# Group-norm preactivation, binarised 3x3 convolution with sign weights, scaled residual add

A Trainium2 kernel in raw Bass, and a series of changes to it. Each change is traced through the code, then its result is given.

The kernel first builds sign weights: the sync queue streams eight loads of `z_sb` and `m_sb` through `ZR` = 3 slots, TensorE forms weighted sums and sums of squares in PSUM, and ScalarE and VectorE turn them into `w_sign`, which TensorE transposes and packs in PSUM, two output halves to a value, for ScalarE and VectorE to copy into `wts`. Images then pass in triples through twelve `x_sb` slots: ScalarE and VectorE take statistics, GpSimd and VectorE form group means and variances, and ScalarE writes the normalised signs. TensorE convolves each triple as numbered tiles over five PSUM banks, ScalarE takes a `fraction` of a partial sum, and VectorE splits the packed sum into `whole` and `low`. VectorE then adds the scaled result to `x_sb` in place, and the sync queue stores it and reloads the slot. Counting semaphores order everything; tile numbers index `first_done`, `part_done`, `rest_done`, `whole_done` and `low_done`.

## The inputs

The reference program's inputs, by name, type and shape:

~~~text
x: float32 [64, 256, 28, 28]
L0_conv_M: float32 [256, 256, 3, 3]
L0_conv_Z: float32 [8, 256, 256, 3, 3]
L0_conv_alpha: float32 [256, 1, 1]
L0_conv_rv: float32 [1, 8]
~~~

## The kernel

This version passes the check below. Parts that the changes do not touch are left out, as marked.

~~~python
from contextlib import ExitStack
import concourse.bass as bass
from concourse import mybir
P = 128
ALU = mybir.AluOpType
ACT = mybir.ActivationFunctionType
BF16 = mybir.dt.bfloat16
F32 = mybir.dt.float32
F32R = mybir.dt.float32r
I32 = mybir.dt.int32
I16 = mybir.dt.int16
U16 = mybir.dt.uint16
GROUPS = 32
GN_EPS = 1e-5
Z_SCALE = 100.0
PACK = 4095
FRACTION = 65536.0
TRI = 3
BODY = 4
TOP_ROWS = 17
SPLIT = 14
STAT_LEAD = 2
OWN_SLOTS = 4
ZR = 3
MR = 2
QR = 4
ACT_DRAWS = 3
def conv_preact(nc, x, M, Z, alpha, rv, out):
    N, C, H, W = x.shape
    K, CO, CI, KH, KW = Z.shape
    HALVES = C // P
    assert H == W and HALVES == 2 and CO == C and CI == C and KH == 3 and KW == 3
    TRIPLES = N // TRI
    BODIES = TRIPLES // BODY
    assert N % TRI == 1 and TRIPLES % BODY == 1 and BODIES > 3 and BODY % 2 == 0
    assert SPLIT * P < PACK / 2 and 9 * C - SPLIT * P < PACK / 2 and 9 * C * (PACK + 1) < 2 ** 24
    PIX = H * W
    HALF_PIX = PIX // 2
    PITCH = W + 1
    SPAN = H * PITCH
    TILES = TRI + 2
    TOP_PIX = TOP_ROWS * PITCH - 1
    MIDDLE = TOP_ROWS * PITCH
    REST = SPAN - 1 - MIDDLE
    HALF_SPAN = SPAN // 2
    SIDE_PIX = (REST // 2 + 1, REST // 2 - 1)
    assert REST % 4 == 2 and HALF_SPAN % PITCH == 0 and TOP_PIX % 2 == 0 and TRI * SIDE_PIX[0] <= 512 and TOP_PIX <= 512
    SLOTS = TRI * BODY
    SIGNS = (H + 2) * PITCH + 2
    TAPS = KH * KW
    CB = 32
    CW = CB * TAPS
    UNITS = HALVES * CI // CB
    LOADS = UNITS // 2
    PARTS = P // CB
    GROUP_UNITS = UNITS // HALVES
    CPG = C // GROUPS
    BLOCK = 32
    assert BLOCK % CPG == 0 and TRI * 4 <= BLOCK
    BUILD_AT = GROUP_UNITS // 2
    TAP_ROUNDS = 3
    QUAD = 32
    ROW_ORDER = (1, 0, 2)
    KQ = P // QUAD
    assert K // KQ == 2 and TAPS == 9
    CONST_STEPS = 2 * 4 + 3 + 1 + 1 + KQ
    DONE_EARLY = UNITS - 2
    PRODUCTS = HALVES * TAPS
    Z_FLOATS = ZR * K * 2 * CW
    X_FLOATS = max(SLOTS * HALVES * PIX, OWN_SLOTS * HALVES * PIX + Z_FLOATS)
# ... lines 71 to 75 left out
    with ExitStack() as ctx:
        def sb(name, shape, dt):
            return ctx.enter_context(nc.sbuf_tensor(name, shape, dt))
        def psum(name, shape, dt):
            return ctx.enter_context(nc.psum_tensor(name, shape, dt))
        def sem(name):
            return ctx.enter_context(nc.semaphore(name))
# ... lines 83 to 109 left out
        x_sb = x_flat[:, 0:SLOTS * HALVES * PIX].rearrange("p (s h f) -> p s h f", h=HALVES, f=PIX)
        z_sb = x_flat[:, OWN_SLOTS * HALVES * PIX:OWN_SLOTS * HALVES * PIX + Z_FLOATS].rearrange(
            "p (r q j f) -> p r q j f", r=ZR, q=K // KQ, j=KQ)
        z_sq = whole[:].bitcast(F32).rearrange("p r t f -> p (r t f)")[:, 0:2 * K * CW].rearrange(
            "p (k f) -> p k f", k=K)
        low_flat = low[:].rearrange("p r t f -> p (r t f)")
        inv = low_flat[:, 0:QR * CW].rearrange("p (r f) -> p r f", r=QR)
        w = low_flat[:, QR * CW:2 * QR * CW].rearrange("p (r f) -> p r f", r=QR)
        w_sign = low_flat[:, 2 * QR * CW:2 * QR * CW + HALVES * PARTS * CW].bitcast(BF16).rearrange(
            "p (c h f) -> p c h f", c=HALVES, h=HALVES)
        conv_ps = [psum(f"conv_ps{i}", [P, 512], F32) for i in range(TILES)]
        wt_ps = [psum(f"wt_ps{i}", [P, 512], F32) for i in range(3)]
        q_ps = [conv_ps[2], conv_ps[3], conv_ps[4], wt_ps[0]]
        a_ps = wt_ps[1:3]
        taps_ps = [conv_ps[1], conv_ps[1], conv_ps[1], conv_ps[2], conv_ps[3], wt_ps[1]]
        rv_loaded = sem("rv_loaded")
        alpha_loaded = sem("alpha_loaded")
        part_loaded = [[sem(f"part_loaded{p}_{i}") for i in range(ZR)] for p in range(K // KQ)]
        last_unit_loaded = sem("last_unit_loaded")
        x_loaded = [sem(f"x_loaded{i}") for i in range(SLOTS)]
        stored = [sem(f"stored{i}") for i in range(SLOTS)]
        const_step = sem("const_step")
        borders_zero = sem("borders_zero")
        mix_step = sem("mix_step")
        z_squares_done = sem("z_squares_done")
        dve_squares_done = sem("dve_squares_done")
        m_squares_done = sem("m_squares_done")
        q_done = sem("q_done")
# ... lines 138 to 143 left out
        taps_done = sem("taps_done")
        act_wts_done = sem("act_wts_done")
        dve_wts_done = sem("dve_wts_done")
        act_sums_done = sem("act_sums_done")
# ... lines 148 to 154 left out
        shift_done = sem("shift_done")
        signs_done = sem("signs_done")
        first_done = sem("first_done")
        rest_done = sem("rest_done")
        part_done = sem("part_done")
        whole_done = sem("whole_done")
        low_done = sem("low_done")
        out_done = sem("out_done")
        rows_done = sem("rows_done")
        def loaded(c, p, u=0):
            if c == LOADS - 1 and p == 1 and u == 1:
                return last_unit_loaded, 16 * KQ
            return part_loaded[p][c % ZR], 16 * (KQ + 1 - p) * (c // ZR + 1)
        def part_number(c, p, u=0):
            return 2 * c + p + 1 + (u if c == LOADS - 1 and p == 1 else 0)
        ALONE = (0, 1, 5)
        def alone(n):
            return len([i for i in ALONE if i < n]) if isinstance(n, int) else len(ALONE)
        def need(eng, s, value):
            if not (isinstance(value, int) and value <= 0):
                eng.wait_ge(s, value)
        def bodies(eng, body):
            body(0, BODY, True, False)
            with eng.Fori(1, BODIES - 1, 1) as r:
                body(r, BODY, False, False)
            body(BODIES - 1, BODY, False, True)
        def width(t, last):
            return 1 if last and t == BODY + 1 else 0 if last and t > BODY + 1 else TRI
        def slot_of(t, j):
            return (TRI * t + j) % SLOTS
        def laps(t, j):
            return (TRI * t + j) // SLOTS
        def columns(b):
            return TOP_PIX if b < TRI else TRI * SIDE_PIX[b - TRI] if b < TILES else HALF_SPAN
        END, ONE = BODY, BODY + 1
        FIRST = tuple(TILES + i for i in range(2 * TRI))
        LAST = tuple((END, b) for b in FIRST) + ((ONE, TILES), (ONE, TILES + 1))
        BEFORE = (TRIPLES - 1) * TRI * HALVES
        def first_tile(k):
            return 0 if isinstance(k, int) and k <= 0 else k * TILES + 1
        LAST_TILE = first_tile(TRIPLES - 1)
        def bank(b):
            return (b + 1) % TILES
        def tile_ahead(t, i, first):
            return FIRST[-1 - i] if first and t == 1 else TILES - 1 - i
        def flat_tile(v, b):
            return v if b < TRI or b >= TILES else v.rearrange("p (j f) -> p j f", j=TRI)
        def image_tile(v, b, skip=0, drop=0):
# ... lines 203 to 207 left out
            start = MIDDLE + (0, SIDE_PIX[0])[b - TRI]
            return v[:, :, start + skip:start + SIDE_PIX[b - TRI] - drop]
        def sums_of_tile(b, at, skip, drop):
            if b < TRI or b >= TILES:
                return conv_ps[at][:, skip:columns(b) - drop]
            v = conv_ps[at][:, 0:columns(b)].rearrange("p (j f) -> p j f", j=TRI)
            return v[:, :, skip:SIDE_PIX[b - TRI] - drop]
        block = ctx.enter_context(nc.Block())
        @block.sync
        def _(sp):
            def load_weights(c):
                b, h = divmod(c, HALVES)
                need(sp, q_done, 2 * (c - ZR + 1))
                need(sp, z_squares_done, 2 * (c - ZR + 1))
                need(sp, dve_squares_done, 2 * (c - ZR + 1))
                need(sp, m_squares_done, c - ZR + 1)
                cols = slice(b * 2 * CW, (b + 1) * 2 * CW)
                for kq in range(K // KQ):
                    if c == LOADS - 1 and kq == 1:
                        for u in range(2):
                            for j in range(KQ):
                                sp.dma_start(z_sb[:, c % ZR, kq, j, u * CW:(u + 1) * CW],
                                             z_v[kq, h, :, :, j, (2 * b + u) * CW:(2 * b + u + 1) * CW]
                                             ).then_inc(last_unit_loaded if u == 1 else part_loaded[kq][c % ZR], 16)
                        break
                    for j in range(KQ):
                        sp.dma_start(z_sb[:, c % ZR, kq, j], z_v[kq, h, :, :, j, cols]
                                     ).then_inc(part_loaded[kq][c % ZR], 16)
                    if kq == 0:
                        sp.dma_start(m_sb[:, c % ZR], m_v[h * P:(h + 1) * P, cols]
                                     ).then_inc(part_loaded[kq][c % ZR], 16)
            def load(r, t, j, first):
                if not (first and laps(t, j) == 0):
                    sp.wait_ge(stored[slot_of(t, j)], (r + laps(t, j)) * 16)
                sp.dma_start(x_sb[:, slot_of(t, j)], x_v[r * SLOTS + TRI * t + j]).then_inc(x_loaded[slot_of(t, j)], 16)
            def store(r, t, j):
                sp.wait_ge(out_done, (r * SLOTS + TRI * t + j + 1) * HALVES)
                sp.dma_start(out_v[r * SLOTS + TRI * t + j], x_sb[:, slot_of(t, j)]).then_inc(stored[slot_of(t, j)], 16)
            for c in range(LOADS):
                load_weights(c)
                if c == 1:
                    load(0, 0, 0, True)
            for i in range(1, SLOTS):
                if i == OWN_SLOTS:
                    sp.wait_ge(q_done, UNITS)
                    sp.wait_ge(z_squares_done, part_number(LOADS - 1, 1, 1))
                    sp.wait_ge(dve_squares_done, part_number(LOADS - 1, 1, 1))
                load(0, i // TRI, i % TRI, True)
                if i == TRI:
                    for h in range(HALVES):
                        sp.dma_start(alpha_sb[:, h:h + 1], alpha_v[h]).then_inc(alpha_loaded, 16)
            def body(r, count, first, last):
                for t in range(count):
                    store(r, t, 0)
                    store(r, t, 1)
                    if width(t + BODY, last) > 0:
                        load(r, t + BODY, 0, first)
                    store(r, t, 2)
                    for j in range(1, width(t + BODY, last)):
                        load(r, t + BODY, j, first)
            bodies(sp, body)
            def store_rows(t, j, r0, r1):
                n = (BODIES - 1) * SLOTS + TRI * t + j
                sp.dma_start(out_v[n][:, :, r0 * W:r1 * W],
                             x_sb[:, slot_of(t, j), :, r0 * W:r1 * W]).then_inc(stored[slot_of(t, j)], 16)
            for j in range(TRI):
                sp.wait_ge(out_done, BEFORE + (j + 1) * HALVES)
                store_rows(END, j, 0, H)
            sp.wait_ge(rows_done, HALVES)
            store_rows(ONE, 0, 0, H // 2)
            sp.wait_ge(out_done, N * HALVES)
            store_rows(ONE, 0, H // 2, H)
            for n in range(SLOTS):
                sp.wait_ge(stored[n], 16 * (len(range(n, N, SLOTS)) + (1 if n == slot_of(ONE, 0) else 0)))
        @block.tensor
        def _(pe):
            def q_sums(c, p):
                for u in range(2):
                    unit, cols = 2 * c + u, slice(u * CW, (u + 1) * CW)
                    pe.wait_ge(*loaded(c, p, u))
                    if p == 0:
                        need(pe, w_done, unit - 3)
                    for j in range(KQ):
                        mm = pe.matmul(q_ps[unit % 4][j * QUAD:(j + 1) * QUAD, 0:CW], mix[:, p],
                                       z_sb[:, c % ZR, p, j, cols], start=p == 0, stop=p == 1)
                    if p == 1:
                        mm.then_inc(q_done, 1)
                if p == 0:
                    for u in range(2):
                        for j in range(KQ):
                            pe.matmul(q_ps[(2 * c + u) % 4][j * QUAD:(j + 1) * QUAD, 0:CW],
                                      one[:, j * QUAD:(j + 1) * QUAD], m_sb[:, c % ZR, u * CW:(u + 1) * CW],
                                      start=False, stop=False)
            def a_sums(c, p):
                for u in range(2):
                    unit = 2 * c + u
                    pe.wait_ge(z_squares_done, part_number(c, p, u))
                    pe.wait_ge(dve_squares_done, part_number(c, p, u))
                    if p == 0:
                        need(pe, a_full, unit - 1)
                    for j in range(KQ):
                        mm = pe.matmul(a_ps[u][j * QUAD:(j + 1) * QUAD, 0:CW], hundredth[:],
                                       z_sq[:, p * KQ + j, u * CW:(u + 1) * CW], start=p == 0, stop=p == 1)
                    if p == 1:
                        mm.then_inc(a_done, 1)
                    elif u == 1:
                        mm.then_inc(a_first_done, 1)
            def pack(n, h):
                ch, g = divmod(n, TAP_ROUNDS)
                v = w_sign[:, ch, h].rearrange("p (i t) -> p t i", t=TAPS)
                for t in range(KW):
                    tap = ROW_ORDER[g] * KW + t
                    o = taps_ps[n][:, t * P:(t + 1) * P]
                    if h == 0:
                        pe.matmul(o, v[:, tap, :], ident[:, 0], start=t == 0, stop=False, skip_group_check=True)
                    else:
                        pe.matmul(o, v[:, tap, :], ident[:, 1], start=False, stop=False, skip_group_check=True)
                        mm = pe.matmul(o, v[:, tap, :], ident[:, 2], start=False, stop=True, skip_group_check=True)
                if h == 1:
                    mm.then_inc(taps_done, 1)
            def pack_early(n):
                pe.wait_ge(w_sign_done, GROUP_UNITS)
                if n == 1:
                    pe.wait_ge(dve_wts_done, 1)
                if n == 2:
                    pe.wait_ge(act_wts_done, 1)
                pack(n, 0)
                pack(n, 1)
            def products(t, b, at, n0, n1):
                for n in range(n0, n1):
                    ch, place = divmod(n, TAPS)
                    row, kw = divmod(place, KW)
                    kh = ROW_ORDER[row]
                    skip = W if kh == 0 and (b < TRI or b >= TILES and (b - TILES) % 2 == 0) else 0
                    drop = W if kh == KH - 1 and (b == TRI + 1 or b >= TILES and (b - TILES) % 2 == 1) else 0
                    shift_by = kh * PITCH + kw
                    e = image_tile(signs[:, t % 2 * TRI:(t % 2 + 1) * TRI, ch, shift_by:shift_by + SPAN], b, skip,
                                   drop)
                    mm = pe.matmul(sums_of_tile(b, at, skip, drop), wts[:, ch, kh * KW + kw], e, start=n == 0,
                                   stop=n == PRODUCTS - 1, skip_group_check=True)
                return mm
            def first_products(t, b, at, images, number, begun=0):
                need(pe, low_done, number - TILES + 1)
                if begun < TAPS:
                    pe.wait_ge(signs_done, images * HALVES - 1)
                    products(t, b, at, begun, TAPS)
                pe.wait_ge(signs_done, images * HALVES)
                products(t, b, at, TAPS, SPLIT).then_inc(first_done, 1)
            def rest_products(t, b, at, number):
                pe.wait_ge(part_done, number + 1)
                products(t, b, at, SPLIT, PRODUCTS).then_inc(rest_done, 1)
            pe.wait_ge(const_step, CONST_STEPS)
            pe.wait_ge(mix_step, K)
            for c in range(LOADS):
                q_sums(c, 0)
                a_sums(c, 0)
                q_sums(c, 1)
                a_sums(c, 1)
                if BUILD_AT <= c < BUILD_AT + TAP_ROUNDS:
                    pack_early(c - BUILD_AT)
            pe.wait_ge(act_wts_done, 1)
            pe.wait_ge(dve_wts_done, 2)
            pe.wait_ge(signs_done, 1)
            products(0, FIRST[0], 0, 0, TAPS)
            pe.wait_ge(w_done, DONE_EARLY)
            pe.wait_ge(w_sign_done, DONE_EARLY)
            pack(TAP_ROUNDS, 0)
            pack(TAP_ROUNDS + 1, 0)
            pe.wait_ge(a_full, UNITS - 1)
            pack(TAP_ROUNDS + 2, 0)
            pe.wait_ge(w_sign_done, UNITS)
            for n in range(TAP_ROUNDS, HALVES * TAP_ROUNDS):
                pack(n, 1)
            products(0, FIRST[1], 1, 0, TAPS)
            def first_triple():
                pe.wait_ge(act_wts_done, 3)
                first_products(0, FIRST[0], 0, 1, 0, TAPS)
                first_products(0, FIRST[1], 1, 1, 1, TAPS)
                pe.wait_ge(act_wts_done, 4)
                rest_products(0, FIRST[0], 0, 0)
                rest_products(0, FIRST[1], 1, 1)
                for i in range(2, 2 * TRI):
                    first_products(0, FIRST[i], i % TILES, i // 2 + 1, i)
                    if i > 2:
                        rest_products(0, FIRST[i - 1], (i - 1) % TILES, i - 1)
            def body(r, count, first, last):
                for t in range(count):
                    k = r * BODY + t
                    if first and t == 0:
                        first_triple()
                        continue
                    for b in range(TILES):
                        number = first_tile(k) + b
                        first_products(t, b, bank(b), k * TRI + min(b + 1, TRI), number)
                        if b == 0:
                            rest_products(t - 1, tile_ahead(t, 0, first), bank(TILES - 1), number - 1)
                        else:
                            rest_products(t, b - 1, bank(b - 1), number - 1)
            bodies(pe, body)
            for i, (t, b) in enumerate(LAST):
                images = N if t == ONE else N - TRI + (b - TILES) // 2
                first_products(t, b, bank(i), images, LAST_TILE + i)
                t, b = LAST[i - 1] if i > 0 else (END - 1, TILES - 1)
                rest_products(t, b, bank(i - 1), LAST_TILE + i - 1)
            rest_products(ONE, TILES + 1, bank(len(LAST) - 1), LAST_TILE + len(LAST) - 1)
        @block.scalar
        def _(act):
            act.dma_start(rv_sb[:], rv.to_broadcast([P, K])).then_inc(rv_loaded, 16)
            def part_squares(c, p, c0=0, c1=2 * CW):
                act.wait_ge(*loaded(c, p, c0 // CW))
                if p == 0:
                    need(act, a_first_done, c)
                else:
                    need(act, a_done, 2 * c)
                nc.scalar.activation(z_sq[:, p * KQ:p * KQ + ACT_DRAWS, c0:c1], z_sb[:, c % ZR, p, 0:ACT_DRAWS, c0:c1],
                                     ACT.Square).then_inc(z_squares_done, 1)
            def unit_inv(c):
                act.wait_ge(a_full, c + 1)
                need(act, w_done, c - QR + 1)
                nc.scalar.activation(inv[:, c % QR], m_sq[:, c // 2 % MR, c % 2 * CW:(c % 2 + 1) * CW],
                                     ACT.Abs_reciprocal_sqrt).then_inc(inv_done, 1)
            def unit_sign(c):
                act.wait_ge(w_done, c + 1)
                b, h = divmod(c // 2, HALVES)
                ch, slot = divmod(b * 2 + c % 2, PARTS)
                nc.scalar.activation(w_sign[:, ch, h, slot * CW:(slot + 1) * CW], w[:, c % QR],
                                     ACT.Sign).then_inc(w_sign_done, 1)
            def copy_taps(n):
                ch, g = divmod(n, TAP_ROUNDS)
                act.wait_ge(taps_done, n + 1)
                nt = TAPS // TAP_ROUNDS
                g = ROW_ORDER[g]
                nc.scalar.activation(wts[:, ch, g * nt:(g + 1) * nt].rearrange("p t o -> p (t o)"),
                                     taps_ps[n][:, 0:nt * P], ACT.Copy).then_inc(act_wts_done, 1)
            def sums(r, t, j, block=None):
                block = t % BODY if block is None else block
                act.wait_ge(x_loaded[slot_of(t, j)], (r + laps(t, j) + 1) * 16)
                n = r * SLOTS + TRI * t + j
                need(act, act_sums_done, (n - alone(n)) * 2)
                x0 = x_sb[:, slot_of(t, j), 0]
                nc.scalar.activation(unread[:, 0], x0, ACT.Copy, scale=1.0 / PIX,
                                     accum_out=chan[:, block, j, 0:1]).then_inc(act_sums_done, 1)
                nc.scalar.activation(unread[:, 1], x0, ACT.Square, scale=1.0 / W,
                                     accum_out=chan[:, block, j, 1:2]).then_inc(act_sums_done, 1)
            def deviation(g, t, j0, j1):
                act.wait_ge(var_done, g + 1)
                nc.scalar.activation(rstd[:, t % BODY, j0:j1], var_eps[:, t % BODY, j0:j1],
                                     ACT.Abs_reciprocal_sqrt).then_inc(rstd_done, 1)
            def half_signs(k, g, t, j, h):
                act.wait_ge(shift_done, g + 1)
                need(act, rest_done, first_tile(k - 1))
                o = signs[:, t % 2 * TRI + j, h, PITCH:(H + 1) * PITCH].rearrange(
                    "p (a b) -> p a b", b=PITCH)[:, :, 1:W + 1]
                nc.scalar.activation(o, x_sb[:, slot_of(t, j), h].rearrange("p (a b) -> p a b", b=W), ACT.Sign,
                                     bias=shift[:, t % BODY, j, h:h + 1],
                                     scale=rstd[:, t % BODY, j, h:h + 1]).then_inc(signs_done, 1)
            def image_signs(k, g, t, j):
                for h in range(HALVES):
                    half_signs(k, g, t, j, h)
            def fraction(b, at, number):
                act.wait_ge(first_done, number + 1)
                need(act, whole_done, number - TILES + 1)
                nc.scalar.activation(part[:, at, 0:columns(b)], conv_ps[at][:, 0:columns(b)], ACT.Copy,
                                     scale=-FRACTION / PACK, bias=FRACTION / 2).then_inc(part_done, 1)
            for c in range(LOADS - 1):
# ... lines 473 to 482 left out
                if c == LOADS - 4:
                    deviation(0, 0, 0, 1)
                    act.wait_ge(borders_zero, 3)
                if c == LOADS - 3:
                    half_signs(0, 0, 0, 0, 0)
# ... lines 488 to 502 left out
            def first_triple():
# ... lines 504 to 519 left out
                image_signs(1, TRI, 1, 1)
                image_signs(1, TRI, 1, 2)
            def second_triple():
                fraction(0, bank(0), first_tile(1))
                sums(0, 2, 0)
                sums(0, 2, 1)
                fraction(1, bank(1), first_tile(1) + 1)
                sums(0, 2, 2)
                fraction(2, bank(2), first_tile(1) + 2)
                sums(0, 3, 0)
                deviation(TRI + 1, 2, 0, TRI)
                fraction(3, bank(3), first_tile(1) + 3)
                image_signs(2, TRI + 1, 2, 0)
                image_signs(2, TRI + 1, 2, 1)
                fraction(4, bank(4), first_tile(1) + 4)
                image_signs(2, TRI + 1, 2, 2)
                sums(0, 3, 1)
            def third_triple():
                fraction(0, bank(0), first_tile(2))
                sums(0, 3, 2)
                sums(0, 4, 0)
                fraction(1, bank(1), first_tile(2) + 1)
                deviation(TRI + 2, 3, 0, TRI)
                sums(0, 4, 1)
                fraction(2, bank(2), first_tile(2) + 2)
                image_signs(3, TRI + 2, 3, 0)
                fraction(3, bank(3), first_tile(2) + 3)
                image_signs(3, TRI + 2, 3, 1)
                fraction(4, bank(4), first_tile(2) + 4)
                image_signs(3, TRI + 2, 3, 2)
                sums(0, 4, 2)
            def body(r, count, first, last):
                for t in range(count):
                    k = r * BODY + t
                    if first and t == 0:
                        first_triple()
                        continue
                    if first and t == 1:
                        second_triple()
                        continue
                    if first and t == 2:
                        third_triple()
                        continue
                    later, then = width(t + STAT_LEAD, last), width(t + 1, last)
                    for b in range(TILES):
                        if b < later:
                            sums(r, t + STAT_LEAD, b)
                        fraction(b, bank(b), first_tile(k) + b)
                        if b == 1:
                            deviation(k + 3, t + 1, 0, then)
                        if 2 <= b < 2 + then:
                            image_signs(k + 1, k + 3, t + 1, b - 2)
            bodies(act, body)
            for i, (t, b) in enumerate(LAST):
                fraction(b, bank(i), LAST_TILE + i)
                if i == 1:
                    deviation(TRIPLES + 2, ONE, 0, 1)
                if i == 2:
                    image_signs(TRIPLES, TRIPLES + 2, ONE, 0)
        @block.gpsimd
        def _(pool):
            made = [0]
            def after(ins):
                made[0] += 1
                ins.then_inc(const_step, 1)
                pool.wait_ge(const_step, made[0])
            after(nc.gpsimd.memset(select[:], 0.0))
            for k in range(KQ):
                after(nc.gpsimd.affine_select(out=select[:, k], in_=select[:, k], compare_op=ALU.not_equal, fill=1.0,
                                              base=-k, pattern=[[-KQ, QUAD]], channel_multiplier=1))
            after(nc.gpsimd.memset(one[:], 0.0))
            after(nc.gpsimd.affine_select(out=one[:], in_=one[:], compare_op=ALU.not_equal, fill=1.0, base=0,
                                          pattern=[[-1, P]], channel_multiplier=1))
            after(nc.gpsimd.memset(hundredth[:], 1.0 / Z_SCALE))
            after(nc.gpsimd.affine_select(out=hundredth[:], in_=hundredth[:], compare_op=ALU.is_ge, fill=0.0, base=0,
                                          pattern=[[-KQ, QUAD]], channel_multiplier=1))
            after(nc.gpsimd.affine_select(out=hundredth[:], in_=hundredth[:], compare_op=ALU.is_ge, fill=0.0,
                                          base=KQ - 1, pattern=[[KQ, QUAD]], channel_multiplier=-1))
            for k, value in enumerate((1.0, PACK + 1.0, -1.0)):
                after(nc.gpsimd.memset(ident[:, k], 0.0))
                after(nc.gpsimd.affine_select(out=ident[:, k], in_=ident[:, k], compare_op=ALU.not_equal, fill=value,
                                              base=0, pattern=[[-1, P]], channel_multiplier=1))
            after(nc.gpsimd.memset(chan[:], 0.0))
            border = signs[:].bitcast(F32).rearrange("p s h f -> p (s h) f")
            rows = border[:, :, PITCH:(H + 1) * PITCH].rearrange("p n (a b) -> p n a b", b=PITCH)
            nc.gpsimd.memset(border[:, :, 0:PITCH], 0.0).then_inc(borders_zero, 1)
            nc.gpsimd.memset(rows[:, :, :, 0:1], 0.0).then_inc(borders_zero, 1)
            nc.gpsimd.memset(border[:, :, (H + 1) * PITCH:SIGNS], 0.0).then_inc(borders_zero, 1)
            def variance(g, t, j0, j1, spot=None):
                pool.wait_ge(grp_done, g + 1)
                v = slice(j0, j1)
                spot = t % BODY if spot is None else spot
                mean = grp[:, spot, v, 0:4:2]
                nc.gpsimd.tensor_tensor(mean_sq[:, t % BODY, v], mean, mean, ALU.mult).then_inc(var_step, 1)
                pool.wait_ge(var_step, g * 2 + 1)
                nc.gpsimd.tensor_tensor(var[:, t % BODY, v], grp[:, spot, v, 1:4:2], mean_sq[:, t % BODY, v],
                                        ALU.subtract).then_inc(var_step, 1)
            for i in range(TRI):
                variance(i, 0, i, i + 1, BODY + i)
            def body(r, count, first, last):
                for t in range(count):
                    if width(t + 1, last) > 0:
                        variance(r * BODY + t + 3, t + 1, 0, width(t + 1, last))
            bodies(pool, body)
            variance(TRIPLES + 2, ONE, 0, 1)
        @block.vector
        def _(dve):
            dve.wait_ge(rv_loaded, 16)
            dve.wait_ge(const_step, 1 + KQ)
            for kq in range(K // KQ):
                nc.vector.tensor_scalar(mix[:, kq], select[:, 0], rv_sb[:, kq * KQ:kq * KQ + 1], None,
                                        ALU.mult).then_inc(mix_step, 1)
            for k in range(1, KQ):
                for kq in range(K // KQ):
                    dve.wait_ge(mix_step, (k - 1) * (K // KQ) + kq + 1)
                    nc.vector.scalar_tensor_tensor(out=mix[:, kq], in0=select[:, k],
                                                   scalar=rv_sb[:, kq * KQ + k:kq * KQ + k + 1], in1=mix[:, kq],
                                                   op0=ALU.mult, op1=ALU.add).then_inc(mix_step, 1)
            def part_squares(c, p, c0=0, c1=2 * CW):
                dve.wait_ge(*loaded(c, p, c0 // CW))
                if p == 0:
                    need(dve, a_first_done, c)
                else:
                    need(dve, a_done, 2 * c)
                z = z_sb[:, c % ZR, p, ACT_DRAWS:KQ, c0:c1]
                nc.vector.tensor_tensor(z_sq[:, p * KQ + ACT_DRAWS:(p + 1) * KQ, c0:c1], z, z,
                                        ALU.mult).then_inc(dve_squares_done, 1)
            def m_squares(c):
                need(dve, inv_done, 2 * (c - MR + 1))
                nc.vector.tensor_tensor(m_sq[:, c % MR], m_sb[:, c % ZR], m_sb[:, c % ZR],
                                        ALU.mult).then_inc(m_squares_done, 1)
            def unit_a_sum(c):
                dve.wait_ge(a_done, c + 1)
                dve.wait_ge(m_squares_done, c // 2 + 1)
                m = m_sq[:, c // 2 % MR, c % 2 * CW:(c % 2 + 1) * CW]
                nc.vector.tensor_tensor(m, a_ps[c % 2][:, 0:CW], m, ALU.add).then_inc(a_full, 1)
            def unit_w(c):
                dve.wait_ge(inv_done, c + 1)
# ... lines 658 to 661 left out
            def copy_taps(n):
# ... lines 663 to 666 left out
                nc.vector.tensor_copy(wts[:, ch, g * nt:(g + 1) * nt].rearrange("p t o -> p (t o)"),
                                      taps_ps[n][:, 0:nt * P]).then_inc(dve_wts_done, 1)
            def steps(n):
                return alone(n) * 6 + (n - alone(n)) * 3
# ... lines 671 to 695 left out
            def half_sums(r, t, j, block=None):
# ... lines 697 to 700 left out
                nc.vector.scalar_tensor_tensor(out=c[:, 3:4], in0=c[:, 2:3], scalar=c[:, 2:3], in1=c[:, 3:4],
                                               op0=ALU.mult, op1=ALU.add).then_inc(dve_sums_done, 1)
            def sums(r, t, j, between):
                half_stats(r, t, j)
                between()
                half_sums(r, t, j)
            def bounded(g, t, j0, j1):
                dve.wait_ge(var_step, (g + 1) * 2)
                nc.vector.tensor_scalar(var_eps[:, t % BODY, j0:j1], var[:, t % BODY, j0:j1], 0.0, GN_EPS, ALU.max,
                                        ALU.add).then_inc(var_done, 1)
            def group_turn(g, t, images, block=None):
                need(dve, act_sums_done, (images - alone(images)) * 2)
                dve.wait_ge(dve_sums_done, images)
                nc.vector.transpose(by_value[:, t % 2], chan[:, t % BODY if block is None else block].rearrange("p j k -> p (j k)")
                                    ).then_inc(grp_step, 1)
            def group_add(g, t):
                dve.wait_ge(grp_step, g * 3 + 1)
                nc.vector.reduce_sum(group_sum[:, t % 2], by_value[:, t % 2].rearrange("p (g c) -> p g c", c=CPG),
                                     axis=mybir.AxisListType.X).then_inc(grp_step, 1)
            def group_scale(g, t):
                dve.wait_ge(grp_step, g * 3 + 2)
                nc.vector.tensor_scalar(group_mean[:, t % 2], group_sum[:, t % 2], 1.0 / CPG, None,
                                        ALU.mult).then_inc(grp_step, 1)
            def group_back(g, t, spot=None):
                spot = t % BODY if spot is None else spot
                dve.wait_ge(grp_step, g * 3 + 3)
                nc.vector.transpose(grp[:, spot].rearrange("p (g c) k -> p g (c k)", c=CPG // 4),
                                    group_mean[:, t % 2].unsqueeze(2).to_broadcast([P, BLOCK // CPG, CPG])
                                    ).then_inc(grp_done, 1)
            def negative_mean(g, t, j0, j1, spot=None):
                spot = t % BODY if spot is None else spot
                dve.wait_ge(rstd_done, g + 1)
                nc.vector.scalar_tensor_tensor(out=shift[:, t % BODY, j0:j1], in0=grp[:, spot, j0:j1, 0:4:2],
                                               scalar=-1.0, in1=rstd[:, t % BODY, j0:j1], op0=ALU.mult,
                                               op1=ALU.mult).then_inc(shift_done, 1)
            def high(v):
                return v.bitcast(I16)[..., 1::2]
# ... lines 738 to 745 left out
            def low_sum(k, t, b, at, number):
                dve.wait_ge(whole_done, number + 1)
                nc.vector.scalar_tensor_tensor(out=image_tile(low[:, t % 2], b),
                                               in0=image_tile(high(whole[:, t % 2]), b), scalar=-float(PACK),
                                               in1=flat_tile(conv_ps[at][:, 0:columns(b)], b), op0=ALU.mult,
                                               op1=ALU.add).then_inc(low_done, 1)
            def tile_sums(k, t, b, at, number):
                high_sum(k, t, b, at, number)
                low_sum(k, t, b, at, number)
            def outputs(t, j, tiles, done, r0=0, r1=H):
                dve.wait_ge(low_done, tiles)
                for h, v in ((1, high(whole[:, t % 2, j])), (0, low[:, t % 2, j])):
                    v = v.rearrange("p (a b) -> p a b", b=PITCH)[:, r0:r1, 0:W]
                    o = x_sb[:, slot_of(t, j), h].rearrange("p (a b) -> p a b", b=W)[:, r0:r1]
                    ins = nc.vector.scalar_tensor_tensor(out=o, in0=v, scalar=alpha_sb[:, h:h + 1], in1=o, op0=ALU.mult,
                                                         op1=ALU.add)
                    if done is not None:
                        ins.then_inc(done, 1)
# ... lines 764 to 807 left out
            def first_triple():
# ... lines 809 to 822 left out
                for j in range(TRI):
                    sums(0, 2, j, lambda: None)
            def late_triple(t):
                start, g = first_tile(t), t + TRI
                images = (t + STAT_LEAD) * TRI
                def groups():
                    group_steps(g, t + 1, images, (t + 1) % BODY)
                def ahead(i):
                    tile_sums(t - 1, t - 1, tile_ahead(t, i, True), bank(TILES - 1 - i), start - 1 - i)
# ... lines 832 to 845 left out
                if t == 1:
                    bounded(g, t + 1, 0, TRI)
                tile_sums(t, t, 1, bank(1), start + 1)
                if t == 1:
                    negative_mean(g, t + 1, 0, TRI)
                half_sums(0, t + STAT_LEAD, 1)
                outputs(t - 1, 2, start, out_done)
                sums(0, t + STAT_LEAD, 2, lambda: tile_sums(t, t, 2, bank(2), start + 2))
            def body(r, count, first, last):
                for t in range(count):
                    k = r * BODY + t
                    if first and t == 0:
                        first_triple()
                        continue
                    later, then = width(t + STAT_LEAD, last), width(t + 1, last)
                    start = first_tile(k)
                    if first:
                        late_triple(t)
                        continue
                    for b in range(TILES):
                        if b == 0:
                            group_turn(k + 3, t + 1, k * TRI + TRI + then)
                        if b == 1:
                            group_back(k + 3, t + 1)
                        if b >= 2 and b - 2 < later and b > 2:
                            sums(r, t + STAT_LEAD, b - 2, lambda: tile_sums(k, t, b - 2, bank(b - 2), start + b - 2))
                        elif b >= 2:
                            tile_sums(k, t, b - 2, bank(b - 2), start + b - 2)
                        elif b == 0 and later > 0:
                            sums(r, t + STAT_LEAD, 0, lambda: tile_sums(k - 1, t - 1, TILES - 2, bank(TILES - 2),
                                                                        start - 2))
                        else:
                            tile_sums(k - 1, t - 1, TILES - 2 + b, bank(TILES - 2 + b), start + b - 2)
                        if 1 <= b < 1 + TRI:
                            outputs(t - 1, b - 1, start, out_done)
                        if b == 0:
                            group_add(k + 3, t + 1)
                            group_scale(k + 3, t + 1)
                        if b == 1:
                            bounded(k + 3, t + 1, 0, then)
                        if b == 2:
                            negative_mean(k + 3, t + 1, 0, then)
            dve.wait_ge(alpha_loaded, 16 * HALVES)
            bodies(dve, body)
            group_turn(TRIPLES + 2, ONE, N)
            tile_sums(TRIPLES - 2, END - 1, TRI, bank(TRI), LAST_TILE - 2)
            group_add(TRIPLES + 2, ONE)
            group_scale(TRIPLES + 2, ONE)
            tile_sums(TRIPLES - 2, END - 1, TRI + 1, bank(TRI + 1), LAST_TILE - 1)
            group_back(TRIPLES + 2, ONE)
            outputs(END - 1, 0, LAST_TILE, out_done)
            bounded(TRIPLES + 2, ONE, 0, 1)
            for i, (t, b) in enumerate(LAST):
                k, end = TRIPLES - 1 + t - END, LAST_TILE + i + 1
                tile_sums(k, t, b, bank(i), LAST_TILE + i)
                if i == 0:
                    outputs(END - 1, 1, LAST_TILE, out_done)
# ... lines 903 to 910 left out
_INS = ['x', 'L0_conv_M', 'L0_conv_Z', 'L0_conv_alpha', 'L0_conv_rv']
def kernel(**inputs):
# ... lines 913 to 918 left out
    for name in _INS:
        a = _np.ascontiguousarray(inputs[name])
        arrays[f"in_{name}_dram"] = a
        args.append(nc.dram_tensor(f"in_{name}_dram", a.shape, _mybir.dt.from_np(a.dtype), kind="ExternalInput").ap())
    args.append(nc.dram_tensor("out_0_dram", inputs["x"].shape, _mybir.dt.float32, kind="ExternalOutput").ap())
# ... lines 924 to 927 left out
~~~

## The check

Each version is built for the chip and then run in the instruction-level simulator with its race detector on. The run must end, and the outputs must be finite and agree with the reference within bounds. A version can fail by a data race (a PSUM bank conflict among them), a semaphore race, a deadlock, NaN or inf, wrong values, a read of memory that it has not written, or a refusal by the build. The simulator fills memory that was never written with NaN and refuses most reads of bytes that still belong to an earlier tile.

## Change 1, to the kernel above

~~~diff
--- before.py
+++ after.py
@@ -534,20 +534,7 @@
                 fraction(4, bank(4), first_tile(1) + 4)
                 image_signs(2, TRI + 1, 2, 2)
                 sums(0, 3, 1)
-            def third_triple():
-                fraction(0, bank(0), first_tile(2))
                 sums(0, 3, 2)
-                sums(0, 4, 0)
-                fraction(1, bank(1), first_tile(2) + 1)
-                deviation(TRI + 2, 3, 0, TRI)
-                sums(0, 4, 1)
-                fraction(2, bank(2), first_tile(2) + 2)
-                image_signs(3, TRI + 2, 3, 0)
-                fraction(3, bank(3), first_tile(2) + 3)
-                image_signs(3, TRI + 2, 3, 1)
-                fraction(4, bank(4), first_tile(2) + 4)
-                image_signs(3, TRI + 2, 3, 2)
-                sums(0, 4, 2)
             def body(r, count, first, last):
                 for t in range(count):
                     k = r * BODY + t
@@ -557,15 +544,15 @@
                     if first and t == 1:
                         second_triple()
                         continue
-                    if first and t == 2:
-                        third_triple()
-                        continue
                     later, then = width(t + STAT_LEAD, last), width(t + 1, last)
+                    late = first and t == 2
                     for b in range(TILES):
-                        if b < later:
+                        if b < later and not late:
                             sums(r, t + STAT_LEAD, b)
                         fraction(b, bank(b), first_tile(k) + b)
-                        if b == 1:
+                        if b < later and late:
+                            sums(r, t + STAT_LEAD, b)
+                        if b == (2 if late else 1):
                             deviation(k + 3, t + 1, 0, then)
                         if 2 <= b < 2 + then:
                             image_signs(k + 1, k + 3, t + 1, b - 2)
~~~

The change removes `third_triple`, moves `sums(0, 3, 2)` to the end of `second_triple`, and runs triple 2 in the general loop with `sums` after `fraction` and `deviation` at `b == 2`. Two things are to be checked: whether every `x_loaded` wait in the moved `sums` calls can be met without later ScalarE work, and whether `var_done` can reach the value `deviation` awaits at its new place.

`sums(0, 3, 2)` waits for `x_loaded[11]` at 16. That load comes from the loop `for i in range(1, SLOTS)`, past the same waits as slot 10, on which the preceding `sums(0, 3, 1)` already relies. `sums(0, 4, 2)` waits for `x_loaded[2]` at 32, which needs `out_done` at 6. `late_triple(1)` calls `outputs(t - 1, 2, start, out_done)` behind `negative_mean(g, t + 1, 0, TRI)`. That one needs `rstd_done` at 5, given by `deviation(TRI + 1, 2, 0, TRI)` in `second_triple`. No later ScalarE work is asked for.

`deviation(5, 3, 0, 3)` waits for `var_done` at 6. The calls formerly ahead of it, `fraction` for tiles 11 and 12, `sums(0, 3, 2)` and `sums(0, 4, 0)`, still precede it, and VectorE's code is unchanged. Newly ahead are `sums(0, 4, 1)`, `fraction` for tile 13 and `sums(0, 4, 2)`. Tile 13 needs `whole_done` and `low_done` at 9, `part_done` at 12 and `signs_done` at 18. Tile 8 closes `late_triple(1)`, tile 11's `fraction` gives the 12, and images 6 to 8 are signed in `second_triple`. None needs this `deviation`, so no circle forms.

Verdict: it passes the check.

Result: the version passed the check.

## Change 2, to the kernel above

~~~diff
--- before.py
+++ after.py
@@ -414,7 +414,7 @@
         def _(act):
             act.dma_start(rv_sb[:], rv.to_broadcast([P, K])).then_inc(rv_loaded, 16)
             def part_squares(c, p, c0=0, c1=2 * CW):
-                act.wait_ge(*loaded(c, p, c0 // CW))
+                act.wait_ge(*loaded(c, p))
                 if p == 0:
                     need(act, a_first_done, c)
                 else:
@@ -636,7 +636,7 @@
                                                    scalar=rv_sb[:, kq * KQ + k:kq * KQ + k + 1], in1=mix[:, kq],
                                                    op0=ALU.mult, op1=ALU.add).then_inc(mix_step, 1)
             def part_squares(c, p, c0=0, c1=2 * CW):
-                dve.wait_ge(*loaded(c, p, c0 // CW))
+                dve.wait_ge(*loaded(c, p))
                 if p == 0:
                     need(dve, a_first_done, c)
                 else:
~~~

The change makes `part_squares` on ScalarE and VectorE wait on `loaded(c, p)` whatever `c0` is. Two things are to be checked: whether `loaded(c, p)` covers both column halves of `z_sb` for every part loaded in whole-width transfers, and whether squares of the last part's second half read `z_sb` only after the transfers counted by `last_unit_loaded` have landed.

`loaded(c, p)` takes `u` = 0. For each part but the last, `load_weights` issues `KQ` = 4 transfers `2 * CW` wide on `part_loaded[p][c % ZR]`, plus `m_sb` for part 0. The threshold rises by 80 or 64 per lap, the full count of those transfers, so both halves are covered.

For `c` = 7 and part 1 the four `u` = 0 transfers bring `part_loaded[1][1]` to 192, while the four `u` = 1 transfers count on `last_unit_loaded`. `part_squares` with `c0` = `CW` reads `CW:2 * CW`, yet now waits for 192 and for `a_done` at 14. The 14 comes from `a_sums` of loads 0 to 6, and none of those waits on `last_unit_loaded`.

192 proves nothing of the later transfers, which count on `last_unit_loaded`. ScalarE's `Square` reads draws 0 to 2 of `z_sb` unordered against them; a chip could square load 4's bytes. VectorE's draw 3 has the same gap, but ScalarE reads draw 0, the first of the four issued. The read races with the write.

Verdict: it fails with a data race.

Result: the version failed with a data race.

~~~text
RaceCondition: Single-core race (core 0)
READ(x_sb) without proper synchronization with prior op WRITE(x_sb) that updates last_unit_loaded to 16, but this READ only waited on last_unit_loaded >= 0. The prior op is SDMA packets on HWDGE queue of SP (qSPDynamicHW) engines 0,1,2,3,4,5,6,7,8,9,10,11,12,13,14,15 (#73 on engine 0).
Prior Instruction I-145 :  SP DMACopy out=[dt.float32@x_sb_set+13472:[[20096, 128], [1, 1], [1, 288]]] in=[dt.float32@in_L0_conv_Z_dram_set+2656224:[[2304, 32], [589824, 4], [1, 288]]] queue=qSPDynamicHW mode=Copy oob_is_err=True cce_op=AluOpType.bypass single_packet=False ant_dge_precooked=False  update:S[last_unit_loaded]+=16
[cut]
~~~

## Change 3, to the kernel above

~~~diff
--- before.py
+++ after.py
@@ -859,31 +859,29 @@
                         continue
                     later, then = width(t + STAT_LEAD, last), width(t + 1, last)
                     start = first_tile(k)
-                    if first:
-                        late_triple(t)
-                        continue
+                    turn = {1: 3, 2: 1}.get(t, 0) if first else 0
                     for b in range(TILES):
-                        if b == 0:
+                        if b == turn:
                             group_turn(k + 3, t + 1, k * TRI + TRI + then)
-                        if b == 1:
+                        if b == turn + 1:
                             group_back(k + 3, t + 1)
                         if b >= 2 and b - 2 < later and b > 2:
                             sums(r, t + STAT_LEAD, b - 2, lambda: tile_sums(k, t, b - 2, bank(b - 2), start + b - 2))
                         elif b >= 2:
                             tile_sums(k, t, b - 2, bank(b - 2), start + b - 2)
                         elif b == 0 and later > 0:
-                            sums(r, t + STAT_LEAD, 0, lambda: tile_sums(k - 1, t - 1, TILES - 2, bank(TILES - 2),
-                                                                        start - 2))
+                            sums(r, t + STAT_LEAD, 0, lambda: tile_sums(k - 1, t - 1, tile_ahead(t, 1, first),
+                                                                        bank(TILES - 2), start - 2))
                         else:
-                            tile_sums(k - 1, t - 1, TILES - 2 + b, bank(TILES - 2 + b), start + b - 2)
+                            tile_sums(k - 1, t - 1, tile_ahead(t, 1 - b, first), bank(TILES - 2 + b), start + b - 2)
                         if 1 <= b < 1 + TRI:
                             outputs(t - 1, b - 1, start, out_done)
-                        if b == 0:
+                        if b == turn:
                             group_add(k + 3, t + 1)
                             group_scale(k + 3, t + 1)
-                        if b == 1:
+                        if b == turn + 1:
                             bounded(k + 3, t + 1, 0, then)
-                        if b == 2:
+                        if b == min(turn + 2, TILES - 1):
                             negative_mean(k + 3, t + 1, 0, then)
             dve.wait_ge(alpha_loaded, 16 * HALVES)
             bodies(dve, body)
~~~

The change replaces VectorE's `late_triple` calls with the general loop, placing the group steps by `turn` and choosing earlier tiles through `tile_ahead`. Two things are to be checked: whether `bounded` and `negative_mean` at their new places form no circular wait with ScalarE's `deviation` and `fraction`, and whether each `tile_ahead` tile is paired with the `bank` and number under which TensorE produced it.

In triple 1 `turn` is 3, so `bounded(4, ...)` and `negative_mean(4, ...)` stand at `b == 4`, behind tile 8. `group_turn` asks for `act_sums_done` at 12. `sums(0, 2, 2)` and tile 8's `fraction` both precede `deviation(TRI + 1, 2, 0, TRI)` on ScalarE, so `bounded` frees `deviation`, which frees `negative_mean`. In triple 2 `group_turn` asks for 18, given by `sums(0, 3, 2)` behind tile 11's `fraction`, which needs `whole_done` and `low_done` at 7; triple 1 ended at 9. `bounded(5, ...)` follows tile 11 and `negative_mean(5, ...)` follows tile 12, whose fractions precede `deviation(TRI + 2, 3, 0, TRI)`. In triple 3 `group_turn` asks for 24, ending `third_triple`, whose fractions need `whole_done` up to 11, reached by tile 10. No wait closes a circle.

In triple 1 `tile_ahead` gives `FIRST[4]` with `bank(3)` = 4 and number 4, then `FIRST[5]` with `bank(4)` = 0 and number 5. TensorE's `first_triple` uses `i % TILES` and number `i`: the same pairs. Later triples get tiles 3 and 4 with banks 4 and 0, numbered `start - 2` and `start - 1`, matching `bank(b)` and `first_tile(k) + b`.

Verdict: it passes the check.

Result: the version passed the check.
